# A change to a kernel

A Trainium2 kernel in Tile. Each change is traced through the code before it is run; then its result is given, and at the end why.

## The reference

~~~python
import numpy as np
import jax
import jax.numpy as jnp
def _softmax(x, axis=-1):
    return jax.nn.softmax(x, axis=axis)
def _gelu(x):
    return jax.nn.gelu(x, approximate=True)
def _silu(x):
    return jax.nn.silu(x)
def _sigmoid(x):
    return jax.nn.sigmoid(x)
def _layernorm(x, axis=-1, eps=1e-05):
    m = jnp.mean(x, axis=axis, keepdims=True)
    v = jnp.var(x, axis=axis, keepdims=True)
    return (x - m) / jnp.sqrt(v + eps)
def _scatter_add(tgt, idx, src, axis=0):
    return tgt.at[idx].add(src)
def _segment_sum(src, seg, n):
    return jax.ops.segment_sum(src, seg, n)
kernel_name = 'mk_macaron_d1_jaxref_r4_16e6c2'
def setup_inputs(seed: int=0):
    np.random.seed(seed)
    _w = jnp.asarray
    def _L0_attn_setup():
        import jax, jax.numpy as jnp
        import numpy as np
        B, T, C = (4, 1024, 256)
        H = 16
        LS = 64
        EPS = 1e-06
        def rmsnorm(x, w):
            xf = x.astype(jnp.float32)
            y = xf * jax.lax.rsqrt(jnp.mean(xf * xf, axis=-1, keepdims=True) + EPS)
            return y.astype(x.dtype) * w
        key = jax.random.key(seed)
        k1, k2, k3 = jax.random.split(key, 3)
        x = jax.random.normal(k1, (B, T, C), dtype=jnp.float32)
        w_qkv = jax.random.normal(k2, (C, 3 * C), dtype=jnp.float32) * (1.0 / np.sqrt(C))
        ln_w = jnp.ones((C,), dtype=jnp.float32)
        w_proj = jax.random.normal(k3, (C, C), dtype=jnp.float32) * (1.0 / np.sqrt(C))
        return {'x': x, 'w_qkv': w_qkv, 'ln_w': ln_w, 'w_proj': w_proj}
    _L0_attn_in = _L0_attn_setup()
    def _L0_ffn_setup():
        import jax, jax.numpy as jnp
        import numpy as np
        B, S, H = (4, 512, 256)
        E, K = (8, 2)
        I_R, I_S = (4 * H, 8 * H)
        CAP_FACTOR = 1.25
        SCALE = 1.0
        key = jax.random.key(seed)
        ks = jax.random.split(key, 9)
        std = 0.02
        return {'x': jax.random.normal(ks[0], (B, S, H), jnp.float32), 'router_w': std * jax.random.normal(ks[1], (E, H), jnp.float32), 'rg': std * jax.random.normal(ks[2], (E, H, I_R), jnp.float32), 'ru': std * jax.random.normal(ks[3], (E, H, I_R), jnp.float32), 'rd': std * jax.random.normal(ks[4], (E, I_R, H), jnp.float32), 'sg': std * jax.random.normal(ks[5], (H, I_S), jnp.float32), 'su': std * jax.random.normal(ks[6], (H, I_S), jnp.float32), 'sd': std * jax.random.normal(ks[7], (I_S, H), jnp.float32)}
    _L0_ffn_in = _L0_ffn_setup()
    _d = {'L0_attn_x': _L0_attn_in['x'], 'L0_attn_w_qkv': _L0_attn_in['w_qkv'], 'L0_attn_ln_w': _L0_attn_in['ln_w'], 'L0_attn_w_proj': _L0_attn_in['w_proj'], 'L0_ffn_router_w': _L0_ffn_in['router_w'], 'L0_ffn_rg': _L0_ffn_in['rg'], 'L0_ffn_ru': _L0_ffn_in['ru'], 'L0_ffn_rd': _L0_ffn_in['rd'], 'L0_ffn_sg': _L0_ffn_in['sg'], 'L0_ffn_su': _L0_ffn_in['su'], 'L0_ffn_sd': _L0_ffn_in['sd']}
    _x0 = _d['L0_attn_x']
    _d['L0_attn_x'] = jax.random.normal(jax.random.fold_in(jax.random.key(seed), 1), (2, 2048, 256), dtype=_x0.dtype)
    del _x0
    return _d
def reference(L0_attn_x, L0_attn_w_qkv, L0_attn_ln_w, L0_attn_w_proj, L0_ffn_router_w, L0_ffn_rg, L0_ffn_ru, L0_ffn_rd, L0_ffn_sg, L0_ffn_su, L0_ffn_sd):
    def _L0_attn_ref(x, w_qkv, ln_w, w_proj):
        import jax, jax.numpy as jnp
        import numpy as np
        B, T, C = (4, 1024, 256)
        H = 16
        LS = 64
        EPS = 1e-06
        def rmsnorm(x, w):
            xf = x.astype(jnp.float32)
            y = xf * jax.lax.rsqrt(jnp.mean(xf * xf, axis=-1, keepdims=True) + EPS)
            return y.astype(x.dtype) * w
        Bx, Tx, Cx = x.shape
        ng = Tx // LS
        hd = Cx // H
        xg = x.reshape(Bx, ng, LS, Cx)
        qkv = jnp.einsum('bglc,cd->bgld', xg, w_qkv)
        q, k, v = jnp.split(qkv, 3, axis=-1)
        q = rmsnorm(q, ln_w)
        k = rmsnorm(k, ln_w)
        q = q.reshape(Bx, ng, LS, H, hd).transpose(0, 1, 3, 2, 4)
        k = k.reshape(Bx, ng, LS, H, hd).transpose(0, 1, 3, 2, 4)
        v = v.reshape(Bx, ng, LS, H, hd).transpose(0, 1, 3, 2, 4)
        scale = 1.0 / np.sqrt(hd)
        att = jnp.einsum('bghqd,bghkd->bghqk', q, k) * scale
        causal = jnp.tril(jnp.ones((LS, LS), dtype=bool))
        att = jnp.where(causal, att, -jnp.finfo(att.dtype).max)
        att = jax.nn.softmax(att, axis=-1)
        y = jnp.einsum('bghqk,bghkd->bghqd', att, v)
        y = y.transpose(0, 1, 3, 2, 4).reshape(Bx, Tx, Cx)
        return jnp.einsum('btc,cd->btd', y, w_proj)
    def _L0_ffn_ref(x, router_w, rg, ru, rd, sg, su, sd):
        import jax, jax.numpy as jnp
        import numpy as np
        B, S, H = (4, 512, 256)
        E, K = (8, 2)
        I_R, I_S = (4 * H, 8 * H)
        CAP_FACTOR = 1.25
        SCALE = 1.0
        b, s, h = x.shape
        T = b * s
        capacity = max(int(CAP_FACTOR * T / E), 1)
        xf = x.reshape(T, h)
        eps = jnp.finfo(x.dtype).eps
        xn = xf * jax.lax.rsqrt(jnp.mean(xf * xf, axis=-1, keepdims=True) + eps)
        logits = xn @ router_w.T
        probs = jax.nn.softmax(logits, axis=-1)
        topk_p, topk_i = jax.lax.top_k(probs, K)
        rw = topk_p / jnp.sum(topk_p, axis=-1, keepdims=True)
        one_hot = jax.nn.one_hot(topk_i, E, dtype=x.dtype)
        mask = one_hot.sum(1)
        wdense = (one_hot * rw[..., None]).sum(1)
        sel = mask.T.astype(bool)
        order = jnp.argsort(~sel, axis=1, stable=True)
        dispatch = order[:, :capacity]
        count = sel.sum(axis=1)
        valid = (jnp.arange(capacity)[None, :] < count[:, None]).astype(x.dtype)
        xg = xf[dispatch]
        gate = jax.nn.silu(jnp.einsum('ech,ehi->eci', xg, rg))
        up = jnp.einsum('ech,ehi->eci', xg, ru)
        eout = jnp.einsum('eci,eih->ech', gate * up, rd)
        w = jnp.take_along_axis(wdense.T, dispatch, axis=1)
        contrib = eout * (w * valid)[..., None]
        routed = jnp.zeros_like(xf).at[dispatch.reshape(-1)].add(contrib.reshape(-1, h))
        shared = jax.nn.silu(x @ sg) * (x @ su) @ sd
        return shared + SCALE * routed.reshape(b, s, h)
    x = L0_attn_x
    x = x + 0.5 * _L0_ffn_ref(_layernorm(x, axis=-1), L0_ffn_router_w, L0_ffn_rg, L0_ffn_ru, L0_ffn_rd, L0_ffn_sg, L0_ffn_su, L0_ffn_sd)
    x = x + _L0_attn_ref(_layernorm(x, axis=-1), L0_attn_w_qkv, L0_attn_ln_w, L0_attn_w_proj)
    x = x + 0.5 * _L0_ffn_ref(_layernorm(x, axis=-1), L0_ffn_router_w, L0_ffn_rg, L0_ffn_ru, L0_ffn_rd, L0_ffn_sg, L0_ffn_su, L0_ffn_sd)
    return x
_drawn_inputs = setup_inputs
def setup_inputs(seed=0):
    import zlib
    import numpy as np
    out = dict(_drawn_inputs(seed))
    spreads = {'L0_attn_ln_w': (1.0, 0.2)}
    factors = {'L0_ffn_router_w': 3.758, 'L0_ffn_rg': 3.293, 'L0_ffn_ru': 3.254, 'L0_ffn_rd': 3.248}
    for name, (base, spread) in spreads.items():
        noise = np.random.default_rng([zlib.crc32(name.encode()), seed]).standard_normal(out[name].shape)
        drawn = base * np.exp(spread * noise) if base else spread * noise
        out[name] = jnp.asarray(drawn.astype(out[name].dtype))
    for name, factor in factors.items():
        out[name] = (out[name] * factor).astype(out[name].dtype)
    return out
~~~

## The kernel

This version passes the check below. Parts that the changes do not touch are left out, as marked.

~~~python
from contextlib import ExitStack, nullcontext
import concourse.bass as bass
import concourse.tile as tile
from concourse import mybir
from concourse._compat import with_exitstack
from concourse.masks import make_identity
F32 = mybir.dt.float32
F32R = mybir.dt.float32r
F16 = mybir.dt.float16
BF16 = mybir.dt.bfloat16
I32 = mybir.dt.int32
U32 = mybir.dt.uint32
AF = mybir.ActivationFunctionType
ALU = mybir.AluOpType
AX = mybir.AxisListType
PSUM = bass.MemoryType.PSUM
DRAM = bass.MemoryType.DRAM
P = 128
H = 256
T = 4096
XW = 260
RT = 10
NB = 8
BT = 512
E = 8
CAP = 640
IR = 1024
IS = 2048
LN_EPS = 1e-5
RMS_EPS = 1.1920929e-07
SUBS = ((0, 384), (384, 256))
TERMS = ((0, 0), (0, 1), (1, 0))
class Ring:
    def __init__(self, pool):
        self.x = [pool.tile([P, 2, RT * P], F32R, name=f"ring{i}") for i in range(2)]
        self.pos = 4
        self.segs = []
    def take(self, n, align=1):
        p = -(-self.pos // align) * align
        self.pos = p + n
        seg = {"p": p, "n": n, "free": False}
        self.segs.append(seg)
        return seg
    def may(self, seg, t):
        q = seg["p"] + t % seg["n"] - RT
        return all(s["free"] for s in self.segs if s is not seg and s["p"] <= q < s["p"] + s["n"])
    def col(self, seg, t):
        return (seg["p"] + t % seg["n"]) % RT * P
    def runs(self, seg, t, nt):
        out = []
        while nt:
            c = self.col(seg, t)
            n = min(nt, RT - c // P)
            out.append((c, n))
            t, nt = t + n, nt - n
        return out
class Net:
    def __init__(self, ctx, tc):
        self.tc = tc
        self.nc = nc = tc.nc
        pool = lambda name, bufs, **k: ctx.enter_context(tc.tile_pool(name=name, bufs=bufs, **k))
        self.cst = pool("cst", 1)
        self.wsh = pool("wsh", 1)
        self.tok = pool("tok", 6)
        self.ring = Ring(pool("xt", 1))
        self.sm = pool("sm", 2)
        self.dr = pool("dr", 1, space=DRAM)
        self.ps_gu = pool("ps_gu", 3, space=PSUM)
        self.pend = None
        self.anchor = None
        c = self.cst
        self.ident = c.tile([P, P], F32, name="ident")
        make_identity(nc, self.ident)
        self.tri = c.tile([P, P], BF16, name="tri")
        nc.gpsimd.memset(self.tri, 1.0)
        nc.gpsimd.affine_select(
            out=self.tri, in_=self.tri, pattern=[[1, P]], compare_op=ALU.is_gt,
            fill=0.0, base=0, channel_multiplier=-1)
        self.ones = c.tile([P, P], BF16, name="ones")
        nc.gpsimd.memset(self.ones, 1.0)
        self.iota8 = c.tile([P, E], F32, name="iota8")
        for e in range(E):
            nc.gpsimd.memset(self.iota8[:, e:e + 1], float(e))
        self.mhalf = c.tile([P, 8], F32, name="mhalf")
        nc.gpsimd.memset(self.mhalf, -0.5)
        self.e1 = c.tile([P, 4], F32, name="e1")
        nc.gpsimd.memset(self.e1, 2.718281828459045)
        tk = c.tile([P, 32], I32, name="tk")
        nc.gpsimd.iota(tk, pattern=[[P, 32]], base=0, channel_multiplier=1)
        self.tokid = c.tile([P, 32], F32, name="tokid")
        nc.vector.tensor_copy(self.tokid, tk)
    def phase(self, name, ntok, nout, nx=1):
        ctx = ExitStack()
        tc = self.tc
        pool = lambda n, bufs, **k: ctx.enter_context(
            tc.tile_pool(name=f"{name}_{n}", bufs=bufs, reuse_waits="tile", **k))
        self.ntok = ntok
        self.hp = pool("hp", 2)
        self.xs = pool("xs", nx)
        self.raw = pool("raw", 2)
        self.at = pool("at", 1)
        self.ps_out = pool("po", nout, space=PSUM)
        self.ps_m = pool("pm", 5 - nout, space=PSUM)
        ctx.callback(lambda: self.defer(None))
        return ctx
    def m1(self, shape, dt, name):
        return self.ps_m.tile(shape, dt, name=name, tag="m")
    def defer(self, f):
        p, self.pend = self.pend, f
        if p is not None:
            p()
    def split(self, hi, lo, src, eng="act"):
        nc = self.nc
        if eng == "act":
            nc.scalar.copy(hi, src)
        else:
            nc.vector.tensor_copy(hi, src)
        nc.vector.tensor_tensor(out=lo, in0=src, in1=hi.bitcast(F32), op=ALU.subtract)
    def load_router(self, router_w):
        nc = self.nc
        r = self.raw.tile([E, H], F32, name="rtr", tag="raw2")
        nc.sync.dma_start(out=r, in_=router_w)
        self.rwt = self.cst.tile([P, 2, P], F32R, name="rwt")
        nc.vector.memset(self.rwt.bitcast(F32), 0.0)
        p = self.m1([P, 2, E], F32, "prt")
        for k in range(2):
            nc.tensor.transpose(p[:, k, :], r[:, k * P:(k + 1) * P], self.ident[:E, :E])
        self.split(self.rwt[:, :, 0:E], self.rwt[:, :, E:2 * E], p)
    def load_shared(self, sg, su, sd):
        nc = self.nc
        w = self.wsh
        self.sgu = w.tile([P, 16, 2, 2, 2, P], F32R, name="sgu")
        self.sdw = w.tile([P, 16, 2, H], F32R, name="sdw")
        for c in range(0, 16, 2):
            r = self.raw.tile([P, 2, 2, 2 * P], F32, name=f"rs{c}", tag="raw")
# ... lines 136 to 138 left out
            for j in range(2):
                src = r[:, :, :, j * P:(j + 1) * P]
                self.split(self.sgu[:, c + j, 0], self.sgu[:, c + j, 1], src)
            r2 = self.raw.tile([P, 2, H], F32, name=f"rd{c}", tag="raw2")
            nc.sync.dma_start(out=r2, in_=sd[c * P:(c + 2) * P].rearrange("(k p) f -> p k f", p=P))
            self.split(self.sdw[:, c:c + 2, 0], self.sdw[:, c:c + 2, 1], r2)
    def stats(self, x, mv, rstd):
        nc = self.nc
        st = self.sm.tile([P, 6], F32, name="st")
        nc.vector.bn_stats(out=st, in_=x)
        nc.vector.bn_aggr(out=mv, in_=st)
        ve = self.sm.tile([P, 1], F32, name="ve")
        nc.vector.tensor_scalar_add(ve, mv[:, 1:2], LN_EPS)
        nc.gpsimd.tensor_tensor(out=rstd, in0=ve, in1=self.mhalf[:, :1], op=ALU.pow)
    def normalize(self, x, X, mv, rstd):
        self.nc.vector.tensor_scalar(
            out=X, in0=x, scalar1=mv[:, 0:1], scalar2=rstd, op0=ALU.subtract, op1=ALU.mult)
    def transpose_split(self, X, hi, lo):
        p = self.m1([P, 2, P], F32, "ptx")
        for k in range(2):
            self.nc.tensor.transpose(p[:, k, :], X[:, k * P:(k + 1) * P], self.ident)
        self.split(hi, lo, p)
    def to_ring(self, X, seg, t):
        c = self.ring.col(seg, t)
        self.transpose_split(X, *[x[:, :, c:c + P] for x in self.ring.x])
    def front_new(self):
        fb = {"X": [None] * 4, "n": 0}
        fb["mv"] = self.sm.tile([P, 4, 2], F32, name="mv")
        fb["rstd"] = self.sm.tile([P, 4], F32, name="rstd")
        return fb
    def route_init(self, n):
        nc = self.nc
        c = self.cst
        R = {"sc": False, "key": f"scatter{n}"}
        R["run"] = c.tile([P, E], BF16, name=f"run{n}")
        nc.gpsimd.memset(R["run"], 0.0)
        R["xg"] = self.dr.tile([E * CAP, XW], F32, name=f"xg{n}")
        R["acc"] = self.dr.tile([T, H], F32, name=f"acc{n}")
        return R
    def logits(self, fb, t0, nt):
        nc = self.nc
        p = self.m1([P, nt, 2 * E], F32, "pl")
        if nt == 1:
            (c, _), = self.ring.runs(fb["seg"], t0, 1)
            for k in range(2):
                for a in range(2):
                    nc.tensor.matmul(
                        p[:, 0, :], lhsT=self.ring.x[a][:, k, c:c + P], rhs=self.rwt[:, k, 0:2 * E],
                        start=(k == 0 and a == 0), stop=(k == 1 and a == 1))
        else:
            pl = self.m1([P, nt * P], F32, "plt")
            n = 0
            for c, m in self.ring.runs(fb["seg"], t0, nt):
                for k in range(2):
                    for a in range(2):
                        nc.tensor.matmul(
                            pl[:, n:n + m * P], lhsT=self.rwt[:, k, :], rhs=self.ring.x[a][:, k, c:c + m * P],
                            start=(k == 0 and a == 0), stop=(k == 1 and a == 1))
                n += m * P
            lt = self.xs.tile([2 * E, BT], F32, name="lt", bufs=1)[:, :n]
            nc.scalar.copy(lt, pl[:2 * E])
            for t in range(nt):
                nc.tensor.transpose(p[:, t, :], lt[:, t * P:(t + 1) * P], self.ident[:2 * E, :2 * E])
        if t0 == 0:
            fb["L"] = self.sm.tile([P, 4, E], F32, name="L")
        L = fb["L"][:, t0:t0 + nt, :]
        nc.vector.tensor_copy(L, p[:, :, 0:E])
        nc.vector.tensor_tensor(out=L, in0=L, in1=p[:, :, E:2 * E], op=ALU.add)
        yield
    def route(self, R, b, fb):
        nc = self.nc
        sm = self.sm
        mv, rstd = fb["mv"], fb["rstd"]
        js = slice(b * 4, b * 4 + 4)
        rs = sm.tile([P, 4], F32, name="rs")
        nc.vector.tensor_tensor(out=rs, in0=rstd, in1=rstd, op=ALU.mult)
        nc.vector.tensor_tensor(out=rs, in0=rs, in1=mv[:, :, 1], op=ALU.mult)
        nc.vector.tensor_scalar_add(rs, rs, RMS_EPS)
        nc.gpsimd.tensor_tensor(out=rs, in0=rs, in1=self.mhalf[:, :4], op=ALU.pow)
        yield
        L = fb["L"]
        nc.vector.tensor_tensor(out=L, in0=L, in1=rs.unsqueeze(2).to_broadcast([P, 4, E]), op=ALU.mult)
        mx = sm.tile([P, 4, E], F32, name="mx")
        ix = sm.tile([P, 4, E], U32, name="ix")
# ... lines 223 to 225 left out
        dl = sm.tile([P, 4], F32, name="dl")
        nc.vector.tensor_tensor(out=dl, in0=mx[:, :, 1], in1=mx[:, :, 0], op=ALU.subtract)
        nc.gpsimd.tensor_tensor(out=dl, in0=self.e1, in1=dl, op=ALU.pow)
        ef = sm.tile([P, 4, 2], F32, name="ef")
        nc.vector.tensor_copy(ef, ix[:, :, 0:2])
        yield
        oh = sm.tile([P, 4, 2, E], F32, name="oh")
# ... lines 233 to 235 left out
        M = sm.tile([P, 4, E], BF16, name="M")
        nc.vector.tensor_tensor(out=M, in0=oh[:, :, 0, :], in1=oh[:, :, 1, :], op=ALU.add)
        C = sm.tile([P, 4, E], BF16, name="C")
# ... lines 239 to 246 left out
        pk = sm.tile([P, 4, 2, E], F32, name="pk")
        nc.vector.tensor_tensor(
            out=pk, in0=oh, in1=pp.unsqueeze(2).to_broadcast([P, 4, 2, E]), op=ALU.mult)
        pos = sm.tile([P, 4, 2], F32, name="pos")
        nc.vector.tensor_reduce(out=pos, in_=pk, axis=AX.X, op=ALU.add)
        yield
        df = sm.tile([P, 4, 2], F32, name="df")
# ... lines 254 to 258 left out
        di = sm.tile([P, 4, 2], I32, name="di")
        nc.vector.tensor_copy(di, df)
        w1 = sm.tile([P, 4], F32, name="w1")
        nc.vector.tensor_scalar_add(w1, dl, 1.0)
        nc.vector.reciprocal(w1, w1)
        nc.vector.tensor_scalar_mul(w1, w1, 0.5)
        nc.vector.tensor_tensor(out=dl, in0=dl, in1=w1, op=ALU.mult)
        nc.vector.tensor_tensor(out=w1, in0=w1, in1=dl, op=ALU.subtract)
        yield
        for t in range(4):
            with self.tc.issue_after(self.anchor.ins) if self.anchor else nullcontext():
                self.scatter(R, b, fb, t, di, w1, dl, ef)
            yield
    def scatter(self, R, b, fb, t, di, w1, dl, ef):
        nc = self.nc
        if True:
            X = fb["X"][t]
            for c, v in ((0, self.tokid[:, b * 4 + t:b * 4 + t + 1]), (1, w1[:, t:t + 1]), (2, dl[:, t:t + 1]),
                         (3, ef[:, t, 0:1])):
                nc.gpsimd.tensor_copy(X[:, H + c:H + c + 1], v)
            for k in range(2):
                i = nc.gpsimd.indirect_dma_start(
                    out=R["xg"][:, :],
                    out_offset=bass.IndirectOffsetOnAxis(ap=di[:, t, k:k + 1], axis=0),
                    in_=X, in_offset=None, bounds_check=E * CAP - 1, oob_is_err=False).ins
                if R["sc"]:
                    self.tc.declare_no_dep(i, group=R["key"], reason="each scatter writes rows of its own")
                R["sc"] = True
                self.tc.add_to_no_dep_group(R["key"], i)
    def gate_up(self, wc, runs, h, tanh=False):
# ... lines 289 to 291 left out
        for i in range(2):
            p = self.ps_gu.tile([P, n], F32, name="pgu", tag="gu")
# ... lines 294 to 304 left out
            if i == 0:
                s = self.hp.tile([P, BT], F32, name="sl", tag="sl")[:, :n]
# ... lines 307 to 315 left out
        yield
    def down(self, outs, nt, h, wd, c, nch):
        nc = self.nc
        for t in range(nt):
            o = outs[t // 2][:, (t % 2) * H:(t % 2 + 1) * H]
            for j, (a, w) in enumerate(TERMS):
                nc.tensor.matmul(
                    o, lhsT=h[a][:, t * P:(t + 1) * P], rhs=wd[:, w, :],
                    start=(c == 0 and j == 0 and t % 2 == 0), stop=(c == nch - 1 and j == 2),
                    skip_group_check=True)
    def hbuf(self):
        hh = self.hp.tile([P, self.ntok], F32R, name="hh")
        hl = self.hp.tile([P, self.ntok], F32R, name="hl")
        return hh, hl
    def res_load(self, src, b):
        res = []
        for i in range(2):
            r = self.tok.tile([P, 2, H], F32, name="xr", bufs=2)
            self.nc.sync.dma_start(
                out=r, in_=src[b * BT + i * 2 * P:b * BT + (i + 1) * 2 * P].rearrange("(t p) f -> p t f", p=P))
            res.append(r)
        return res
    def shared(self, b, seg, src, dst, tanh=False, res=None):
        nc = self.nc
        outs = [self.ps_out.tile([P, BT], F32, name="po", tag="po") for _ in range(2)]
        for c in range(16):
# ... lines 342 to 345 left out
            def fin(c=c, h=h):
                self.down(outs, 4, h, self.sdw[:, c], c, 16)
                if c < 15:
                    return
                for i in range(2):
                    nc.vector.scalar_tensor_tensor(
                        out=res[i], in0=outs[i].rearrange("p (t f) -> p t f", f=H), scalar=0.25 if tanh else 0.5,
                        in1=res[i], op0=ALU.mult, op1=ALU.add)
                    nc.sync.dma_start(
                        out=dst[b * BT + i * 2 * P:b * BT + (i + 1) * 2 * P].rearrange("(t p) f -> p t f", p=P),
                        in_=res[i])
            self.defer(fin)
            yield
    def expert_load(self, R, e, hold):
        nc = self.nc
        xe = [None] * 5
        hold["id"] = self.sm.tile([P, 5], I32, name="eid")
        hold["w"] = self.sm.tile([P, 5], F32, name="ew")
        for t in range(7):
            if t < 5:
                xe[t] = self.tok.tile([P, XW], F32, name="y")
                nc.sync.dma_start(out=xe[t], in_=R["xg"][e * CAP + t * P:e * CAP + (t + 1) * P])
            if t == 1:
                hold["seg"] = self.ring.take(5, 5)
            if t >= 2:
                x = xe[t - 2]
                self.to_ring(x, hold["seg"], t - 2)
                w = hold["w"][:, t - 2:t - 1]
                nc.gpsimd.tensor_copy(hold["id"][:, t - 2:t - 1], x[:, H:H + 1])
                nc.vector.tensor_scalar(
                    out=w, in0=x[:, H + 3:H + 4], scalar1=float(e), scalar2=x[:, H + 1:H + 2],
                    op0=ALU.is_equal, op1=ALU.mult)
                nc.vector.tensor_tensor(out=w, in0=w, in1=x[:, H + 2:H + 3], op=ALU.add)
            yield
    def experts(self, R, rg, ru, rd, cur, after):
        nc = self.nc
        for e in range(E):
            seg, ids, wts = cur["seg"], cur["id"], cur["w"]
            outs = [self.ps_out.tile([P, BT], F32, name="po", tag="po") for _ in range(3)]
            cur = {}
            nxt = self.expert_load(R, e + 1, cur) if e < E - 1 else after()
            for c in range(8):
                r = self.raw.tile([P, 2, 2, P], F32, name="re", tag="raw")
                for i, s in enumerate((rg, ru)):
                    nc.sync.dma_start(
                        out=r[:, i], in_=s[e, :, c * P:(c + 1) * P].rearrange("(k p) f -> p k f", p=P))
                r2 = self.raw.tile([P, H], F32, name="re2", tag="raw2")
                nc.sync.dma_start(out=r2, in_=rd[e, c * P:(c + 1) * P])
                wc = self.raw.tile([P, 2, 2, 2, P], F32R, name="wc")
                self.split(wc[:, 0], wc[:, 1], r)
                wd = self.raw.tile([P, 2, H], F32R, name="wd")
                self.split(wd[:, 0], wd[:, 1], r2)
                h = self.hbuf()
                for t0, n in SUBS:
                    hs = [a[:, t0:t0 + n] for a in h]
                    for _ in self.gate_up(wc, self.ring.runs(seg, t0 // P, n // P), hs):
                        pass
                def fin(e=e, c=c, h=h, wd=wd, outs=outs, ids=ids, wts=wts):
                    self.down(outs, 5, h, wd, c, 8)
                    if c < 7:
                        return
                    key = R["key"], e
                    for t in range(5):
                        eo = self.raw.tile([P, H], F32, name="eo", bufs=4)
                        o = outs[t // 2][:, (t % 2) * H:(t % 2 + 1) * H]
                        if t % 2:
                            nc.scalar.activation(eo, o, AF.Copy, scale=wts[:, t:t + 1])
                        else:
                            nc.vector.tensor_scalar_mul(eo, o, wts[:, t:t + 1])
                        i = nc.gpsimd.indirect_dma_start(
                            out=R["acc"][:, :], out_offset=bass.IndirectOffsetOnAxis(ap=ids[:, t:t + 1], axis=0),
                            in_=eo, in_offset=None, bounds_check=T - 1, oob_is_err=False, compute_op=ALU.add).ins
                        if t:
                            self.tc.declare_no_dep(i, group=str(key), reason="an expert's tokens are distinct")
                        self.tc.add_to_no_dep_group(str(key), i)
                self.defer(fin)
                next(nxt, None)
            seg["free"] = True
            for _ in nxt:
                pass
    def attn_init(self, w_qkv, ln_w, w_proj):
        nc = self.nc
        a = self.at
        self.wqkv = a.tile([P, 2, 2, 3 * H], F32R, name="wqkv")
        self.wpr = a.tile([P, 2, 2, H], F32R, name="wpr")
        for k in range(2):
            for c0, n in ((0, 2 * H), (2 * H, H)):
                r = a.tile([P, 2 * H], F32, name="rq", tag="q32")[:, :n]
                nc.sync.dma_start(out=r, in_=w_qkv[k * P:(k + 1) * P, c0:c0 + n])
                self.split(self.wqkv[:, 0, k, c0:c0 + n], self.wqkv[:, 1, k, c0:c0 + n], r)
        wp = w_proj.rearrange("(j r c) f -> r j c f", r=2, c=16)
        for k in range(2):
            r = a.tile([P, H], F32, name="rp", tag="yy")
            for j in range(8):
                nc.sync.dma_start(out=r[j * 16:(j + 1) * 16], in_=wp[k, j])
            self.split(self.wpr[:, 0, k], self.wpr[:, 1, k], r)
        self.lnw = a.tile([P, H], F32, name="lnw")
        nc.sync.dma_start(out=self.lnw, in_=ln_w.unsqueeze(0).to_broadcast([P, H]))
        self.id16 = a.tile([P, P], F16, name="id16")
        nc.vector.tensor_copy(self.id16, self.ident)
        self.mask = a.tile([P, 64], F32, name="mask")
        m2 = a.tile([P, 64], F32, name="m2")
        for m, base in ((self.mask, 0), (m2, -64)):
            nc.gpsimd.memset(m, 0.0)
            nc.gpsimd.affine_select(
                out=m, in_=m, pattern=[[-1, 64]], compare_op=ALU.is_ge, fill=-3.0e38,
                base=base, channel_multiplier=1)
        nc.vector.tensor_copy(self.mask[64:P], m2[64:P])
        self.QS = a.tile([P, 8, 2, 2, 4, 16], F16, name="QS")
        nc.gpsimd.memset(self.QS, 0.0)
        self.V2 = []
        for i in range(2):
            v = a.tile([P, 2, 2, 8, 34], F16, name=f"V2{i}")
            nc.gpsimd.memset(v[:, :, 0, :, 32:33], 1.0)
            nc.gpsimd.memset(v[:, :, 1, :, 32:33], 0.0)
            self.V2.append(v)
    def attn_tile(self, R, j, x2, new_fb):
        nc = self.nc
        a = self.at
        y = self.tok.tile([P, H], F32, name="y")
        nc.sync.dma_start(out=y, in_=R["acc"][j * P:(j + 1) * P])
        yield
        yield
        mv = self.sm.tile([P, 2], F32, name="amv")
        rstd = self.sm.tile([P, 1], F32, name="arstd")
        self.stats(y, mv, rstd)
        yield
        X = a.tile([P, H], F32, name="Xa")
        self.normalize(y, X, mv, rstd)
        yield
        V2 = self.V2[j % 2]
        hi = a.tile([P, 2, P], F32R, name="axh")
        lo = a.tile([P, 2, P], F32R, name="axl")
        self.transpose_split(X, hi, lo)
        yield
        yield
        pqk = self.m1([P, 2, H], F32, "pqk")
        self.project(pqk.rearrange("p a b -> p (a b)"), hi, lo, self.wqkv[:, :, :, 0:2 * H])
        ss = self.sm.tile([P, 2], F32, name="ss")
        qk = a.tile([P, 2, H], F32, name="qk", tag="q32")
        for i in range(2):
            nc.scalar.activation(qk[:, i, :], pqk[:, i, :], AF.Square, accum_out=ss[:, i:i + 1])
        nc.vector.tensor_scalar(
            out=ss, in0=ss, scalar1=1.0 / H, scalar2=1e-6, op0=ALU.mult, op1=ALU.add)
        nc.gpsimd.tensor_tensor(out=ss, in0=ss, in1=self.mhalf[:, :2], op=ALU.pow)
        yield
        yield
        for i in range(2):
            nc.vector.scalar_tensor_tensor(
                out=qk[:, i, :], in0=pqk[:, i, :], scalar=ss[:, i:i + 1], in1=self.lnw,
                op0=ALU.mult, op1=ALU.mult)
        for i in range(2):
            if i == 0:
                for r in range(2):
                    src = qk[:, 0, :].rearrange("p (j r c) -> p j r c", r=2, c=16)[:, :, r, :]
                    src = src.unsqueeze(2).to_broadcast([P, 8, 2, 16])
                    s = self.QS[:, :, r, r]
                    nc.scalar.copy(s[:, :, 0:2, :], src)
                    self.anchor = nc.gpsimd.tensor_tensor(
                        out=s[:, :, 2:4, :], in0=src, in1=s[:, :, 0:2, :], op=ALU.subtract)
            else:
                s = a.tile([P, 16, 4, 16], F16, name="ks")
                src = qk[:, 1, :].rearrange("p (h c) -> p h c", c=16).unsqueeze(2).to_broadcast([P, 16, 2, 16])
                nc.scalar.copy(s[:, :, 0::2, :], src)
                self.anchor = nc.gpsimd.tensor_tensor(
                    out=s[:, :, 1::2, :], in0=src, in1=s[:, :, 0::2, :], op=ALU.subtract)
        QT = a.tile([P, 2, 16, 64], F16, name="QT")
        KT = a.tile([P, 8, P], F16, name="KT")
        for g in range(2):
            nc.sync.dma_start_transpose(
                out=QT[:, g], in_=self.QS[g * 64:(g + 1) * 64].rearrange("p j r s a c -> p (j r s a c)"))
        nc.sync.dma_start_transpose(out=KT, in_=s.rearrange("p h a c -> p (h a c)"))
        yield
        pv = self.m1([P, H], F32, "pv")
        self.project(pv, hi, lo, self.wqkv[:, :, :, 2 * H:])
        vs = a.tile([P, 2, H], F16, name="vs")
        nc.scalar.copy(vs[:, 0, :], pv)
        nc.vector.tensor_tensor(out=vs[:, 1, :], in0=pv, in1=vs[:, 0, :], op=ALU.subtract)
        yield
        S = a.tile([P, 16, 64], F32, name="S")
        for g in range(2):
            p = self.m1([P, 8, 64], F32, "psc")
            for jj in range(8):
                nc.tensor.matmul(
                    p[:, jj, :], lhsT=QT[:, g, 2 * jj:2 * jj + 2, :].rearrange("p r q -> p (r q)"),
                    rhs=KT[:, jj, g * 64:(g + 1) * 64], start=True, stop=True)
            nc.vector.tensor_tensor(
                out=S[:, g * 8:(g + 1) * 8, :], in0=p,
                in1=self.mask.unsqueeze(1).to_broadcast([P, 8, 64]), op=ALU.add)
            yield
        mx = self.sm.tile([P, 16], F32, name="amx")
        nc.vector.tensor_reduce(out=mx, in_=S, axis=AX.X, op=ALU.max)
        self.anchor = nc.gpsimd.tensor_tensor(
            out=S, in0=S, in1=mx.unsqueeze(2).to_broadcast([P, 16, 64]), op=ALU.subtract)
        for g in range(2):
# ... lines 541 to 545 left out
        nc.scalar.activation(S, S, AF.Exp, scale=0.25)
        yield
        e16 = a.tile([P, 16, 2, 64], F16, name="e16")
        nc.scalar.copy(e16[:, :, 0, :], S)
        self.anchor = nc.gpsimd.tensor_tensor(out=e16[:, :, 1, :], in0=S, in1=e16[:, :, 0, :], op=ALU.subtract)
        ET = a.tile([P, 16, P], F16, name="ET")
# ... lines 552 to 554 left out
        Y = a.tile([P, 2, 8, 16], F32, name="Y", tag="yy")
        for g in range(2):
            py = self.m1([P, 8, 33], F32, "py")
            for jj in range(8):
                for l in range(2):
                    nc.tensor.matmul(
                        py[:, jj, :], lhsT=ET[:, g * 8 + jj, :], rhs=V2[:, g, l, jj, 0:33], start=(l == 0), stop=(l == 1))
            rc = self.sm.tile([P, 8], F32, name="rc")
            nc.vector.reciprocal(rc, py[:, :, 32])
            for r in range(2):
                sl = slice(r * 64, (r + 1) * 64)
                nc.vector.tensor_tensor(
                    out=Y[sl, g], in0=py[sl, :, r * 16:(r + 1) * 16],
                    in1=rc[sl].unsqueeze(2).to_broadcast([64, 8, 16]), op=ALU.mult)
            yield
        p = self.m1([P, 2, 2, 64], F32, "pyt")
        for g in range(2):
            nc.tensor.transpose(
                p[:, g].rearrange("p r q -> p (r q)"), Y[:, g].rearrange("p j c -> p (j c)"), self.ident)
        yt = [a.tile([P, 2, P], F32R, name=f"yt{i}") for i in range(2)]
        self.split(*[t.rearrange("p r (g q) -> p r g q", q=64) for t in yt], p.rearrange("p g r q -> p r g q"))
        yield
        po = self.m1([P, H], F32, "pao")
        self.project(po, yt[0], yt[1], self.wpr)
        nc.vector.tensor_tensor(out=y, in0=po, in1=y, op=ALU.add)
        nc.sync.dma_start(out=x2[j * P:(j + 1) * P], in_=y)
        yield
        yield from self.front_steps(y, j % 4, new_fb)
    def project(self, ps, hi, lo, w):
        i = 0
        for k in range(2):
            for (x, v) in TERMS:
                self.nc.tensor.matmul(
                    ps, lhsT=(hi, lo)[x][:, k, :], rhs=w[:, v, k, :], start=(i == 0), stop=(i == 5))
                i += 1
    def front_steps(self, y, t, new_fb):
        fb = new_fb(t)
        self.stats(y, fb["mv"][:, t, :], fb["rstd"][:, t:t + 1])
        yield
        X = self.xs.tile([P, XW], F32, name="X")
        fb["X"][t] = X
        self.normalize(y, X[:, :H], fb["mv"][:, t, :], fb["rstd"][:, t:t + 1])
        yield
        while not self.ring.may(fb["seg"], t):
            yield "stall"
        self.to_ring(X, fb["seg"], t)
        fb["n"] += 1
        yield
    def load_tile(self, src, b, t):
        y = self.tok.tile([P, H], F32, name="y")
        self.nc.sync.dma_start(out=y, in_=src[b * BT + t * P:b * BT + (t + 1) * P])
        return y
    def block_front(self, src, b, fb):
        for t in range(4):
            y = self.load_tile(src, b, t)
            yield
            yield from self.front_steps(y, t, lambda t: fb)
class Tiles:
    def __init__(self, make, count, gap):
        self.make, self.count, self.gap = make, count, gap
        self.slot = 0
        self.live = []
        self.extra = []
        self.nxt = 0
    def done(self):
        return self.nxt == self.count and not self.live
# ... lines 621 to 638 left out
def run_slots(tiles, until):
    while not until():
        for _ in tiles.steps():
            pass
# ... lines 643 to 662 left out
def macaron(ctx, tc, x, w_qkv, ln_w, w_proj, router_w, rg, ru, rd, sg, su, sd, out):
# ... lines 664 to 670 left out
    x2 = n.dr.tile([T, H], F32, name="x2")
    fbs = {}
    def new_fb(h, b):
        def get(t):
            if t == 0:
                fb = fbs[(h, b)] = n.front_new()
                if h == 1 and b > NA:
                    fb["seg"] = fbs[(1, NA)]["seg"]
                else:
                    fb["seg"] = n.ring.take(1 if h == 1 and b == NA else 4)
            return fbs[(h, b)]
        return get
    def tail(R, h, b, t):
        fb = fbs[(h, b)]
        if h == 1 and b >= NA:
            yield from n.logits(fb, t, 1)
        elif t == 3:
            yield from n.logits(fb, 0, 4)
        if t == 3:
            yield from n.route(R, b, fbs[(h, b)])
    def tile1(j):
        b, t = divmod(j, 4)
        y = n.load_tile(x, b, t)
        yield
        yield
        yield from n.front_steps(y, t, new_fb(1, b))
        yield from tail(R1, 1, b, t)
    def tile2(j):
        b, t = divmod(j, 4)
        yield from n.attn_tile(R1, j, x2, new_fb(2, b))
        yield from tail(R2, 2, b, t)
    def ready(h, b):
        return lambda: (h, b) in fbs and fbs[(h, b)]["n"] == 4
    def plain_front(src, b, key, align=1, seg=None):
        fb = fbs[key] = n.front_new()
        fb["seg"] = seg or n.ring.take(4, align)
        return n.block_front(src, b, fb)
    def all_shared(key, b, src, dst, **k):
        seg = fbs[key]["seg"]
        yield from n.shared(b, seg, src, dst, **k)
        seg["free"] = True
    def fill(R):
        for e in range(E):
            z = n.raw.tile([P, 5, XW], F32, name="zero")
            nc.gpsimd.memset(z, 0.0)
            nc.vector.tensor_scalar_add(z[:, :, H], n.tokid[:, 0:5], float(T + e * CAP))
            nc.sync.dma_start(out=R["xg"][e * CAP:(e + 1) * CAP].rearrange("(t p) f -> p t f", p=P), in_=z)
            yield
    with n.phase("a", BT, 2, 10):
        n.load_router(router_w)
        tiles = Tiles(tile1, 32, GAP_A)
# ... lines 722 to 731 left out
            drive(all_shared((1, b), b, x, R1["acc"]), tiles, RATE_A)
# ... lines 733 to 739 left out
    with n.phase("c", BT, 2, 6):
# ... lines 741 to 749 left out
            drive(all_shared((3, b), b, R1["acc"], R1["acc"], tanh=True), tiles, RATE_C)
        for b in range(8):
            run_slots(tiles, ready(2, b))
            drive(all_shared((2, b), b, x2, R2["acc"], tanh=True), tiles, RATE_C)
        run_slots(tiles, tiles.done)
        cur = {}
        for _ in n.expert_load(R2, 0, cur):
            pass
    with n.phase("d", CAP, 3):
        n.experts(R2, rg, ru, rd, cur, lambda: iter(()))
NA = 5
RATE_A = 1.3
GAP_A = 3
RATE_C = 2.2
GAP_C = 5
_INS = ['L0_attn_x', 'L0_attn_w_qkv', 'L0_attn_ln_w', 'L0_attn_w_proj', 'L0_ffn_router_w', 'L0_ffn_rg',
        'L0_ffn_ru', 'L0_ffn_rd', 'L0_ffn_sg', 'L0_ffn_su', 'L0_ffn_sd']
_OUTS = [((2, 2048, 256), 'float32')]
def kernel(**inputs):
    import numpy as _np
    import concourse.bacc as _bacc
    import concourse.tile as _tile
    from concourse import mybir as _mybir
    from concourse.bass_utils import run_bass_kernel_spmd as _run
    nc = _bacc.Bacc("TRN2", target_bir_lowering=False, num_devices=1)
    arrays, args = {}, []
    for name in _INS:
        a = _np.ascontiguousarray(inputs[name])
        arrays[f"in_{name}_dram"] = a
        args.append(nc.dram_tensor(f"in_{name}_dram", a.shape, _mybir.dt.from_np(a.dtype), kind="ExternalInput").ap())
    for i, (shape, dtype) in enumerate(_OUTS):
        dt = _mybir.dt.from_np(_np.dtype(dtype))
        args.append(nc.dram_tensor(f"out_{i}_dram", shape, dt, kind="ExternalOutput").ap())
    with _tile.TileContext(nc, schedule_with_timeline_sim=True) as tc:
        macaron(tc, *args)
    r = _run(nc, [arrays], core_ids=[0])
    got = tuple(r.results[0][f"out_{i}_dram"] for i in range(len(_OUTS)))
    return got[0]
~~~

## The check

Each version is built for the chip and then run in the instruction-level simulator with its race detector on. The run must end, and the outputs must be finite and agree with the reference within bounds. A version can fail by a data race, a semaphore race, a deadlock, NaN or inf, wrong values, a read of memory that it has not written, or a refusal by the build. The simulator fills memory that was never written with NaN and refuses most reads of bytes that still belong to an earlier tile. Tile gives a tile its slot at its first write; tiles of one tag take their slots in the order in which the code first writes them, while other ready work may be reordered; a deadlock over slots is found when the kernel is built.

## Change 1, to the kernel above

~~~diff
--- before.py
+++ after.py
@@ -18,7 +18,8 @@
 P = 128
 H = 256
 T = 4096
-XW = 260
+XW = 2 * H + 8
+UP = 2048.0
 RT = 10
 NB = 8
 BT = 512
@@ -61,7 +62,7 @@
         pool = lambda name, bufs, **k: ctx.enter_context(tc.tile_pool(name=name, bufs=bufs, **k))
         self.cst = pool("cst", 1)
         self.wsh = pool("wsh", 1)
-        self.tok = pool("tok", 6)
+        self.tok = pool("tok", YB)
         self.ring = Ring(pool("xt", 1))
         self.sm = pool("sm", 2)
         self.dr = pool("dr", 1, space=DRAM)
@@ -148,19 +149,24 @@
         nc.vector.bn_stats(out=st, in_=x)
         nc.vector.bn_aggr(out=mv, in_=st)
         ve = self.sm.tile([P, 1], F32, name="ve")
-        nc.vector.tensor_scalar_add(ve, mv[:, 1:2], LN_EPS)
+        nc.vector.tensor_scalar(
+            out=ve, in0=mv[:, 1:2], scalar1=LN_EPS, scalar2=1.0 / UP ** 2, op0=ALU.add, op1=ALU.mult)
         nc.gpsimd.tensor_tensor(out=rstd, in0=ve, in1=self.mhalf[:, :1], op=ALU.pow)
-    def normalize(self, x, X, mv, rstd):
-        self.nc.vector.tensor_scalar(
-            out=X, in0=x, scalar1=mv[:, 0:1], scalar2=rstd, op0=ALU.subtract, op1=ALU.mult)
-    def transpose_split(self, X, hi, lo):
-        p = self.m1([P, 2, P], F32, "ptx")
-        for k in range(2):
-            self.nc.tensor.transpose(p[:, k, :], X[:, k * P:(k + 1) * P], self.ident)
-        self.split(hi, lo, p)
-    def to_ring(self, X, seg, t):
-        c = self.ring.col(seg, t)
-        self.transpose_split(X, *[x[:, :, c:c + P] for x in self.ring.x])
+    def planes(self, x, xp, mv, rstd):
+        nc = self.nc
+        z = self.tok.tile([P, H], F32, name="z", bufs=2)
+        nc.vector.tensor_scalar(
+            out=z, in0=x, scalar1=mv[:, 0:1], scalar2=rstd, op0=ALU.subtract, op1=ALU.mult)
+        nc.scalar.mul(xp[:, 0:H], z, 1.0 / UP)
+        nc.vector.scalar_tensor_tensor(
+            out=xp[:, H:2 * H], in0=xp[:, 0:H], scalar=-UP, in1=z, op0=ALU.mult, op1=ALU.add)
+    def turn(self, xp, hi, lo):
+        xt = self.tok.tile([P, 4, P], F16, name="xt", bufs=XTB)
+        self.nc.sync.dma_start_transpose(out=xt, in_=xp[:, 0:2 * H])
+        self.spread(xt, hi, lo)
+    def spread(self, xt, hi, lo):
+        self.nc.gpsimd.tensor_copy(hi, xt[:, 0:2])
+        self.nc.scalar.mul(lo, xt[:, 2:4], 1.0 / UP)
     def front_new(self):
         fb = {"X": [None] * 4, "n": 0}
         fb["mv"] = self.sm.tile([P, 4, 2], F32, name="mv")
@@ -172,7 +178,7 @@
         R = {"sc": False, "key": f"scatter{n}"}
         R["run"] = c.tile([P, E], BF16, name=f"run{n}")
         nc.gpsimd.memset(R["run"], 0.0)
-        R["xg"] = self.dr.tile([E * CAP, XW], F32, name=f"xg{n}")
+        R["xg"] = self.dr.tile([E * CAP, XW], F16, name=f"xg{n}")
         R["acc"] = self.dr.tile([T, H], F32, name=f"acc{n}")
         return R
     def logits(self, fb, t0, nt):
@@ -195,10 +201,11 @@
                             pl[:, n:n + m * P], lhsT=self.rwt[:, k, :], rhs=self.ring.x[a][:, k, c:c + m * P],
                             start=(k == 0 and a == 0), stop=(k == 1 and a == 1))
                 n += m * P
-            lt = self.xs.tile([2 * E, BT], F32, name="lt", bufs=1)[:, :n]
-            nc.scalar.copy(lt, pl[:2 * E])
-            for t in range(nt):
-                nc.tensor.transpose(p[:, t, :], lt[:, t * P:(t + 1) * P], self.ident[:2 * E, :2 * E])
+            for h in range(0, nt, 2):
+                lt = self.xs.tile([2 * E, 2 * P], F32, name="lt", bufs=1)
+                nc.scalar.copy(lt, pl[:2 * E, h * P:(h + 2) * P])
+                for t in range(2):
+                    nc.tensor.transpose(p[:, h + t, :], lt[:, t * P:(t + 1) * P], self.ident[:2 * E, :2 * E])
         if t0 == 0:
             fb["L"] = self.sm.tile([P, 4, E], F32, name="L")
         L = fb["L"][:, t0:t0 + nt, :]
@@ -213,7 +220,8 @@
         rs = sm.tile([P, 4], F32, name="rs")
         nc.vector.tensor_tensor(out=rs, in0=rstd, in1=rstd, op=ALU.mult)
         nc.vector.tensor_tensor(out=rs, in0=rs, in1=mv[:, :, 1], op=ALU.mult)
-        nc.vector.tensor_scalar_add(rs, rs, RMS_EPS)
+        nc.vector.tensor_scalar(
+            out=rs, in0=rs, scalar1=1.0 / UP ** 2, scalar2=RMS_EPS, op0=ALU.mult, op1=ALU.add)
         nc.gpsimd.tensor_tensor(out=rs, in0=rs, in1=self.mhalf[:, :4], op=ALU.pow)
         yield
         L = fb["L"]
@@ -273,9 +281,10 @@
         nc = self.nc
         if True:
             X = fb["X"][t]
+            tag = X[:, 2 * H:XW].bitcast(F32)
             for c, v in ((0, self.tokid[:, b * 4 + t:b * 4 + t + 1]), (1, w1[:, t:t + 1]), (2, dl[:, t:t + 1]),
                          (3, ef[:, t, 0:1])):
-                nc.gpsimd.tensor_copy(X[:, H + c:H + c + 1], v)
+                nc.gpsimd.tensor_copy(tag[:, c:c + 1], v)
             for k in range(2):
                 i = nc.gpsimd.indirect_dma_start(
                     out=R["xg"][:, :],
@@ -358,24 +367,25 @@
             yield
     def expert_load(self, R, e, hold):
         nc = self.nc
-        xe = [None] * 5
-        hold["id"] = self.sm.tile([P, 5], I32, name="eid")
-        hold["w"] = self.sm.tile([P, 5], F32, name="ew")
-        for t in range(7):
-            if t < 5:
-                xe[t] = self.tok.tile([P, XW], F32, name="y")
-                nc.sync.dma_start(out=xe[t], in_=R["xg"][e * CAP + t * P:e * CAP + (t + 1) * P])
-            if t == 1:
-                hold["seg"] = self.ring.take(5, 5)
-            if t >= 2:
-                x = xe[t - 2]
-                self.to_ring(x, hold["seg"], t - 2)
-                w = hold["w"][:, t - 2:t - 1]
-                nc.gpsimd.tensor_copy(hold["id"][:, t - 2:t - 1], x[:, H:H + 1])
-                nc.vector.tensor_scalar(
-                    out=w, in0=x[:, H + 3:H + 4], scalar1=float(e), scalar2=x[:, H + 1:H + 2],
-                    op0=ALU.is_equal, op1=ALU.mult)
-                nc.vector.tensor_tensor(out=w, in0=w, in1=x[:, H + 2:H + 3], op=ALU.add)
+        rows = R["xg"][e * CAP:(e + 1) * CAP]
+        xt = self.at.tile([P, 4, CAP], F16, name="xe", tag="S")
+        nc.sync.dma_start_transpose(out=xt, in_=rows[:, 0:2 * H])
+        tag = self.sm.tile([P, 5, 8], F16, name="tag")
+        nc.sync.dma_start(out=tag, in_=rows[:, 2 * H:XW].rearrange("(t p) f -> p t f", p=P))
+        yield
+        yield
+        tag = tag.bitcast(F32)
+        ids = hold["id"] = self.sm.tile([P, 5], I32, name="eid")
+        w = hold["w"] = self.sm.tile([P, 5], F32, name="ew")
+        seg = hold["seg"] = self.ring.take(5, 5)
+        nc.gpsimd.tensor_copy(ids, tag[:, :, 0])
+        nc.vector.scalar_tensor_tensor(
+            out=w, in0=tag[:, :, 3], scalar=float(e), in1=tag[:, :, 1], op0=ALU.is_equal, op1=ALU.mult)
+        nc.vector.tensor_tensor(out=w, in0=w, in1=tag[:, :, 2], op=ALU.add)
+        yield
+        for t0, n in SUBS:
+            c = self.ring.col(seg, t0 // P)
+            self.spread(xt[:, :, t0:t0 + n], *[x[:, :, c:c + n] for x in self.ring.x])
             yield
     def experts(self, R, rg, ru, rd, cur, after):
         nc = self.nc
@@ -441,10 +451,8 @@
             self.split(self.wpr[:, 0, k], self.wpr[:, 1, k], r)
         self.lnw = a.tile([P, H], F32, name="lnw")
         nc.sync.dma_start(out=self.lnw, in_=ln_w.unsqueeze(0).to_broadcast([P, H]))
-        self.id16 = a.tile([P, P], F16, name="id16")
-        nc.vector.tensor_copy(self.id16, self.ident)
         self.mask = a.tile([P, 64], F32, name="mask")
-        m2 = a.tile([P, 64], F32, name="m2")
+        m2 = self.sm.tile([P, 64], F32, name="m2", bufs=1)
         for m, base in ((self.mask, 0), (m2, -64)):
             nc.gpsimd.memset(m, 0.0)
             nc.gpsimd.affine_select(
@@ -470,15 +478,14 @@
         rstd = self.sm.tile([P, 1], F32, name="arstd")
         self.stats(y, mv, rstd)
         yield
-        X = a.tile([P, H], F32, name="Xa")
-        self.normalize(y, X, mv, rstd)
+        xa = a.tile([P, 2 * H], F16, name="xa")
+        self.planes(y, xa, mv, rstd)
+        yield
         yield
         V2 = self.V2[j % 2]
-        hi = a.tile([P, 2, P], F32R, name="axh")
-        lo = a.tile([P, 2, P], F32R, name="axl")
-        self.transpose_split(X, hi, lo)
-        yield
-        yield
+        hi = a.tile([P, 2, P], F32R, name="axh", tag="th")
+        lo = a.tile([P, 2, P], F32R, name="axl", tag="tl")
+        self.turn(xa, hi, lo)
         pqk = self.m1([P, 2, H], F32, "pqk")
         self.project(pqk.rearrange("p a b -> p (a b)"), hi, lo, self.wqkv[:, :, :, 0:2 * H])
         ss = self.sm.tile([P, 2], F32, name="ss")
@@ -488,6 +495,11 @@
         nc.vector.tensor_scalar(
             out=ss, in0=ss, scalar1=1.0 / H, scalar2=1e-6, op0=ALU.mult, op1=ALU.add)
         nc.gpsimd.tensor_tensor(out=ss, in0=ss, in1=self.mhalf[:, :2], op=ALU.pow)
+        pv = self.m1([P, H], F32, "pv")
+        self.project(pv, hi, lo, self.wqkv[:, :, :, 2 * H:])
+        vs = a.tile([P, 2, H], F16, name="vs")
+        nc.scalar.copy(vs[:, 0, :], pv)
+        nc.vector.tensor_tensor(out=vs[:, 1, :], in0=pv, in1=vs[:, 0, :], op=ALU.subtract)
         yield
         yield
         for i in range(2):
@@ -516,13 +528,7 @@
                 out=QT[:, g], in_=self.QS[g * 64:(g + 1) * 64].rearrange("p j r s a c -> p (j r s a c)"))
         nc.sync.dma_start_transpose(out=KT, in_=s.rearrange("p h a c -> p (h a c)"))
         yield
-        pv = self.m1([P, H], F32, "pv")
-        self.project(pv, hi, lo, self.wqkv[:, :, :, 2 * H:])
-        vs = a.tile([P, 2, H], F16, name="vs")
-        nc.scalar.copy(vs[:, 0, :], pv)
-        nc.vector.tensor_tensor(out=vs[:, 1, :], in0=pv, in1=vs[:, 0, :], op=ALU.subtract)
-        yield
-        S = a.tile([P, 16, 64], F32, name="S")
+        S = a.tile([P, 16, 64], F32, name="S", tag="S")
         for g in range(2):
             p = self.m1([P, 8, 64], F32, "psc")
             for jj in range(8):
@@ -567,13 +573,14 @@
                     out=Y[sl, g], in0=py[sl, :, r * 16:(r + 1) * 16],
                     in1=rc[sl].unsqueeze(2).to_broadcast([64, 8, 16]), op=ALU.mult)
             yield
+        y = self.tok.tile([P, H], F32, name="y")
+        nc.sync.dma_start(out=y, in_=R["acc"][j * P:(j + 1) * P])
         p = self.m1([P, 2, 2, 64], F32, "pyt")
         for g in range(2):
             nc.tensor.transpose(
                 p[:, g].rearrange("p r q -> p (r q)"), Y[:, g].rearrange("p j c -> p (j c)"), self.ident)
-        yt = [a.tile([P, 2, P], F32R, name=f"yt{i}") for i in range(2)]
+        yt = [a.tile([P, 2, P], F32R, name=f"y{i}", tag=i) for i in ("th", "tl")]
         self.split(*[t.rearrange("p r (g q) -> p r g q", q=64) for t in yt], p.rearrange("p g r q -> p r g q"))
-        yield
         po = self.m1([P, H], F32, "pao")
         self.project(po, yt[0], yt[1], self.wpr)
         nc.vector.tensor_tensor(out=y, in0=po, in1=y, op=ALU.add)
@@ -591,13 +598,15 @@
         fb = new_fb(t)
         self.stats(y, fb["mv"][:, t, :], fb["rstd"][:, t:t + 1])
         yield
-        X = self.xs.tile([P, XW], F32, name="X")
+        X = self.xs.tile([P, XW], F16, name="X")
         fb["X"][t] = X
-        self.normalize(y, X[:, :H], fb["mv"][:, t, :], fb["rstd"][:, t:t + 1])
+        self.planes(y, X, fb["mv"][:, t, :], fb["rstd"][:, t:t + 1])
+        yield
         yield
         while not self.ring.may(fb["seg"], t):
             yield "stall"
-        self.to_ring(X, fb["seg"], t)
+        c = self.ring.col(fb["seg"], t)
+        self.turn(X, *[x[:, :, c:c + P] for x in self.ring.x])
         fb["n"] += 1
         yield
     def load_tile(self, src, b, t):
@@ -711,9 +720,10 @@
         seg["free"] = True
     def fill(R):
         for e in range(E):
-            z = n.raw.tile([P, 5, XW], F32, name="zero")
+            z = n.raw.tile([P, 5, XW], F16, name="zero")
             nc.gpsimd.memset(z, 0.0)
-            nc.vector.tensor_scalar_add(z[:, :, H], n.tokid[:, 0:5], float(T + e * CAP))
+            nc.vector.tensor_scalar_add(
+                z[:, :, 2 * H:XW].bitcast(F32)[:, :, 0], n.tokid[:, 0:5], float(T + e * CAP))
             nc.sync.dma_start(out=R["xg"][e * CAP:(e + 1) * CAP].rearrange("(t p) f -> p t f", p=P), in_=z)
             yield
     with n.phase("a", BT, 2, 10):
@@ -762,6 +772,8 @@
 GAP_A = 3
 RATE_C = 2.2
 GAP_C = 5
+XTB = 2
+YB = 5
 _INS = ['L0_attn_x', 'L0_attn_w_qkv', 'L0_attn_ln_w', 'L0_attn_w_proj', 'L0_ffn_router_w', 'L0_ffn_rg',
         'L0_ffn_ru', 'L0_ffn_rd', 'L0_ffn_sg', 'L0_ffn_su', 'L0_ffn_sd']
 _OUTS = [((2, 2048, 256), 'float32')]
@@ -780,7 +792,7 @@
     for i, (shape, dtype) in enumerate(_OUTS):
         dt = _mybir.dt.from_np(_np.dtype(dtype))
         args.append(nc.dram_tensor(f"out_{i}_dram", shape, dt, kind="ExternalOutput").ap())
-    with _tile.TileContext(nc, schedule_with_timeline_sim=True) as tc:
+    with _tile.TileContext(nc) as tc:
         macaron(tc, *args)
     r = _run(nc, [arrays], core_ids=[0])
     got = tuple(r.results[0][f"out_{i}_dram"] for i in range(len(_OUTS)))
~~~

### Trace

1. The diff in order.
- Constants: `XW` 260 → 520 (now fp16), `UP` = 2048, `YB` = 5, `XTB` = 2.
- `tok`: 6 → `YB` buffers. `stats` scales `ve` by 1/UP².
- `normalize`, `transpose_split` and `to_ring` become `planes` (tag `z`), `turn` (tag `xt`, DMA transpose) and `spread`.
- `R["xg"]` becomes fp16. `lt` is halved and looped. `route` rescales `rs`. `scatter` writes four fp32 words in fp16 columns 512..519.
- `expert_load`: one DRAM transpose into `xe` (tag `S`), one tag load, `ring.take` later.
- `attn_init`: `id16` goes, `m2` moves to `sm`.
- `attn_tile`: `xa`, tags `th`/`tl` shared with `yt`, `pv` and `vs` earlier, `y` loaded twice, yields moved.
- `front_steps`: fp16 `X`, one more yield. `fill`: fp16 `zero`. `TileContext` loses the timeline argument.

2. Scale. `ve` = (var + eps)/2048², so `rstd` = 2048/sqrt(var + eps). Then `z` = 2048·xn, and plane 0 = fp16(z/2048) = fp16(xn). Plane 1 = z − 2048·plane0 = 2048·(xn − plane0). For xn = 3.3 the residual is at most about 0.001, so plane 1 stays near 2, and at |xn| = 16 near 16: no fp16 overflow. `spread` divides plane 1 by 2048. The two planes carry about 22 bits. In `route`, rstd²·var/UP² = var/(var + eps), and `RMS_EPS` is added after the multiply, as before. The arithmetic closes.

3. Layout of `turn`. Input is [128, 512] fp16, output [128, 4, 128]. The existing call turns [64, 2048] into `QT[:, g]` = [128, 16, 64], so block k holds columns 128k..128k+127. Blocks 0 and 1 are plane 0, blocks 2 and 3 plane 1, matching `xt[:, 0:2]` and `xt[:, 2:4]`. Row counts 128 and 640 are multiples of 16, the dtype is 2 bytes and the destination is SBUF, as the Trainium skill's DMA page asks. That page warns that two transposing streams corrupt each other; every printed transpose issues from `nc.sync`, so there is one stream.

4. Engine legality. `spread` uses GpSimd on SBUF to SBUF only, and ScalarE likewise. `planes` runs on ScalarE and VectorE, whose inputs all start at partition 0. Nothing new gives GpSimd a PSUM operand. `vs` reads one PSUM tensor and one SBUF tensor.

5. Tag words. Does the fp32 view line up? Column 512 in fp16 is byte 1024, a multiple of 4; eight fp16 columns are four fp32 words, c = 0..3, all written before the scatter. `fill` writes word 0 with T + e·640 + row and zeros elsewhere, so unused rows have an id ≥ 4096, beyond `bounds_check=T - 1`, and weight zero. Row pitch 520 fp16 = 260 fp32, so the bitcast is whole. Loading reads words 0, 3, 1, 2, the same meanings. fp32 bits travelling as fp16 may look like fp16 NaN patterns, but plain copies do not interpret them; the printed arithmetic reads them only through the fp32 view. A check on DMA data would be unknown behaviour.

6. `expert_load` and the ring. `take(5, 5)` gives p a multiple of 5, so columns are 0..4 or 5..9. SUBS give t0 = 0, n = 384 and t0 = 384, n = 256: from column 0, slices 0..384 and 384..640; from column 5, 640..1024 and 1024..1280. No wrap. During expert e the current segment sits in the other five slots. The take is at c = 2 and the writes at c = 3 and c = 4, all before the next expert reads. At c = 7 the generator is exhausted and `next(nxt, None)` is harmless. `xe` has one slot in `at`; its readers are the two spreads, printed before the next `xe`. In phase c, `expert_load` follows `run_slots(tiles, tiles.done)`, so no `S` is alive there.

7. `th`/`tl` sharing. `axh` is written in `turn` and read by both `project` calls with no yield between. `yt` is written by `split` and read by `project`, also with no yield now. No interleaved tile can put a first write inside either life. This closes.

8. `vs` life. Call its step A. The QS step is A+2, S halves at A+3 and A+4, the maximum at A+5. Lines 541 to 545 are left out and presumably copy `vs` into `V2` there. With `GAP_C = 5`, tile j+1 may write `vs` in the same pass. The tiles are separate objects, so the later write waits for the earlier reads; those reads need nothing from the later tile. No cycle is printed.

9. `pqk` holds one of three `m` banks from A to A+2, and `pv` releases within A. Tiles five steps apart do not hold two `pqk` together, leaving two banks to move. PSUM total: 3 + 2 + 3 = 8 banks.

10. `y`. The first copy dies at `planes`; the second is loaded from the same `acc` rows late and dies after `front_steps` runs `planes`, before any "stall". Five slots cover short lives. Writers of `R1["acc"]` for block b include `shared` (1, b) or (3, b) and the experts, which must precede the first read already; the gates lie in left-out lines. `x2` is a separate tensor, so no printed line changes `acc` between the two reads.

11. `X` in phase c has six slots. With planes at 0, turn is at 2, logits at 3, route from 4, and scatters end by about 12 or 13. The seventh `X` comes at +15. In phase a, with ten slots and gap 3, the eleventh comes at +21. Both clear. `lt` has one slot, read by two transposes before the next write, for h = 0 and 2; [16, 256] matches the slice.

12. Space in phase c, rounded to 32 bytes. `cst` 2464, `wsh` 98304, ring 20480, `tok` 5120 + 2048 + 2048 + 4096 = 13312, `hp` 8192 + 4096 = 12288, `xs` 6·1056 + 1024 = 7360. `at`: wqkv/wpr 16384, q32/yy/lnw/mask 4352, QS/V2 8448, xa/th/tl 3072, QT/KT/ks/vs 9216, S/e16/ET 13312, sum 54784. These give 208992. Printed `sm` tiles come to about 3712, for about 212704 against about 212,800. The old version stood about 768 lower. The left-out lines of `route` or `gate_up` may hold a further tile, so the total cannot be finished; the printed part fits by about a hundred bytes.

13. Removed names. `transpose_split`, `to_ring`, `normalize` and `id16` have no remaining printed user; lines 552 to 554 are left out.

14. Forecast. No printed access reads wrong or unwritten bytes, and no cycle was found. The riskiest new access is the fp16 row with fp32 tag words, closed by the matching bitcasts in `scatter`, `fill` and `expert_load`. What remains is the tight phase c space, followed by a builder or simulator rule on the DRAM transpose or the tag bits. A pass is the likelier result.

Verdict before the run: it passes the check (chance of passing: 75 in 100).

### Result

The version produced NaN or inf.

~~~text
NonfiniteError: zero_334 has 12 nonfinite elements, 0.003605769230769231%
~~~

## Trying a fix

The message finds 12 nonfinite elements in `zero_334`; the printed percentage makes the total 332800 = 128·5·520, the whole fp16 `zero` tile. `fill` writes row ids as fp32 words, then its `dma_start` reads the tile as fp16. Ids from 8192 to 16383 keep their low six bits in bits 15 to 10 of the low half, so an id with remainder 31 modulo 32 looks like inf or NaN. For e = 6 ids run from 7936 to 8575: 384 lie from 8192 up, and 384/32 = 12. The fp16 `XW` row set this off. The weights in `scatter` and the `tag` load carry the same risk. Rows must travel as fp32: a pair of finite fp16 values cannot form exponent 255. Declaring `zero`, `X`, `xg` and `tag` as F32 covers every transfer.

~~~diff
--- before.py
+++ after.py
@@ -19,5 +19,5 @@
 H = 256
 T = 4096
-XW = 2 * H + 8
+XW = H + 4
 UP = 2048.0
 RT = 10
@@ -179,5 +179,5 @@
         R["run"] = c.tile([P, E], BF16, name=f"run{n}")
         nc.gpsimd.memset(R["run"], 0.0)
-        R["xg"] = self.dr.tile([E * CAP, XW], F16, name=f"xg{n}")
+        R["xg"] = self.dr.tile([E * CAP, XW], F32, name=f"xg{n}")
         R["acc"] = self.dr.tile([T, H], F32, name=f"acc{n}")
         return R
@@ -282,5 +282,5 @@
         if True:
             X = fb["X"][t]
-            tag = X[:, 2 * H:XW].bitcast(F32)
+            tag = X[:, H:XW]
             for c, v in ((0, self.tokid[:, b * 4 + t:b * 4 + t + 1]), (1, w1[:, t:t + 1]), (2, dl[:, t:t + 1]),
                          (3, ef[:, t, 0:1])):
@@ -370,10 +370,10 @@
         rows = R["xg"][e * CAP:(e + 1) * CAP]
         xt = self.at.tile([P, 4, CAP], F16, name="xe", tag="S")
-        nc.sync.dma_start_transpose(out=xt, in_=rows[:, 0:2 * H])
-        tag = self.sm.tile([P, 5, 8], F16, name="tag")
-        nc.sync.dma_start(out=tag, in_=rows[:, 2 * H:XW].rearrange("(t p) f -> p t f", p=P))
-        yield
-        yield
-        tag = tag.bitcast(F32)
+        half = R["xg"][:, :].bitcast(F16)
+        nc.sync.dma_start_transpose(out=xt, in_=half[e * CAP:(e + 1) * CAP, 0:2 * H])
+        tag = self.sm.tile([P, 5, 4], F32, name="tag")
+        nc.sync.dma_start(out=tag, in_=rows[:, H:XW].rearrange("(t p) f -> p t f", p=P))
+        yield
+        yield
         ids = hold["id"] = self.sm.tile([P, 5], I32, name="eid")
         w = hold["w"] = self.sm.tile([P, 5], F32, name="ew")
@@ -599,7 +599,8 @@
         self.stats(y, fb["mv"][:, t, :], fb["rstd"][:, t:t + 1])
         yield
-        X = self.xs.tile([P, XW], F16, name="X")
+        X = self.xs.tile([P, XW], F32, name="X")
         fb["X"][t] = X
-        self.planes(y, X, fb["mv"][:, t, :], fb["rstd"][:, t:t + 1])
+        xp = X[:, 0:H].bitcast(F16)
+        self.planes(y, xp, fb["mv"][:, t, :], fb["rstd"][:, t:t + 1])
         yield
         yield
@@ -607,5 +608,5 @@
             yield "stall"
         c = self.ring.col(fb["seg"], t)
-        self.turn(X, *[x[:, :, c:c + P] for x in self.ring.x])
+        self.turn(xp, *[x[:, :, c:c + P] for x in self.ring.x])
         fb["n"] += 1
         yield
@@ -721,8 +722,8 @@
     def fill(R):
         for e in range(E):
-            z = n.raw.tile([P, 5, XW], F16, name="zero")
+            z = n.raw.tile([P, 5, XW], F32, name="zero")
             nc.gpsimd.memset(z, 0.0)
             nc.vector.tensor_scalar_add(
-                z[:, :, 2 * H:XW].bitcast(F32)[:, :, 0], n.tokid[:, 0:5], float(T + e * CAP))
+                z[:, :, H], n.tokid[:, 0:5], float(T + e * CAP))
             nc.sync.dma_start(out=R["xg"][e * CAP:(e + 1) * CAP].rearrange("(t p) f -> p t f", p=P), in_=z)
             yield
~~~

Tag words are now read only as fp32, and the fp16 views cover the planes alone, so no finite value is read as a nonfinite pattern. Row bytes stay at 1040 and the `tag` tile at 80, so the space total does not move. The new risk is the fp16 view of the DRAM tile as a transpose source. The earlier stop may also hide a second fault in `expert_load` or the changed attention tile. A pass remains more likely. Chance of passing: 77 in 100.

The patched version passed the check.

The run confirms that the nonfinite report is gone and that the fp16 view of `xg` builds and gives values within bounds; the patched version was not run on a chip. The patch only quiets the check: the same bytes move as before, and nothing of the change is given up. "Rows must travel as fp32" is too strong, since tags in an fp32 tensor of their own would also do. The hunks for `X` and `tag` were not tested alone.

## Why change 1 failed

The rule that decides the case comes from the message: the simulator tests elements in the fp16 type under which the row is moved, whatever their bits stand for. The run does not separate a tile's declared dtype from that of the access, as the patch changes both.

Before the change the row was fp32 throughout, so an id was tested as the finite number that it is.

By the code, the tags are moved by plain same-dtype DMAs and computed on only as fp32. A chip would get the right bytes; only the checker objects.

The trace in hindsight. Step 5 failed. It noted that the bits "may look like fp16 NaN patterns", then closed with "plain copies do not interpret them" and "A check on DMA data would be unknown behaviour". The check's own text lists NaN and inf as a failure, and the row was declared and moved as F16. Working out the low half-words of `float(T + e * CAP)` plus `n.tokid[:, 0:5]` for all eight e would have shown infs at e = 6 and 7. The step tried no id.

The same step left `w1` and `dl` in `X` unexamined. Their fp32 mantissas are arbitrary, so their low halves can also look nonfinite in an F16 tile; the failing run does not show whether any did.

Step 14 called this very access "closed by the matching bitcasts". Matching views settle only the meaning of the bytes, not an element check. It did name the access as the riskiest and "tag bits" as a remaining risk, so the place was found and then dismissed.

To carry over. When fp32 words are packed into a tile declared and moved as fp16, work out whether any value they can take has a half-word whose five fp16 exponent bits are all ones; a few sample values can miss it, since here only one id in 32 from 8192 up has one. The simulator can report them as nonfinite, even where the code only copies them.
